# A change to a kernel

A Trainium2 kernel in Tile for eight cores. Each change is traced through the code before it is run; then its result is given, and at the end why.

## The inputs

From the reference program:

~~~python
kernel_name = 'mk_prb_d1_jaxref_r8_9a3f7e'
_drawn_inputs = setup_float32
def setup_float32(seed: int=0):
    np.random.seed(seed)
    _w = jnp.asarray
    def _L0_attn_setup():
        import jax, jax.numpy as jnp
        import numpy as np
        B, S, E, H = (4, 256, 128, 16)
        D = E // H
        def _split_heads(x):
            b, s, _ = x.shape
            return x.reshape(b, s, H, D).transpose(0, 2, 1, 3)
        key = jax.random.key(0)
        ks = jax.random.split(key, 6)
        scale = 1.0 / np.sqrt(E)
        return {'inputs': jax.random.normal(ks[0], (B, S, E), dtype=jnp.float32), 'Wq': jax.random.normal(ks[1], (E, E), dtype=jnp.float32) * scale, 'bq': jnp.zeros((E,), dtype=jnp.float32), 'Wk': jax.random.normal(ks[2], (E, E), dtype=jnp.float32) * scale, 'bk': jnp.zeros((E,), dtype=jnp.float32), 'Wv': jax.random.normal(ks[3], (E, E), dtype=jnp.float32) * scale, 'bv': jnp.zeros((E,), dtype=jnp.float32), 'Wo': jax.random.normal(ks[4], (E, E), dtype=jnp.float32) * scale, 'bo': jnp.zeros((E,), dtype=jnp.float32)}
    _L0_attn_in = _L0_attn_setup()
    def _L0_ffn_setup():
        import jax, jax.numpy as jnp
        import numpy as np
        TOP_K = 2
        key = jax.random.key(0)
        k0, k1, k2, k3, k4 = jax.random.split(key, 5)
        B, S, D, H, E = (4, 256, 128, 256, 8)
        x = jax.random.normal(k0, (B, S, D), dtype=jnp.float32)
        router_w = jax.random.normal(k1, (E, D), dtype=jnp.float32) * D ** (-0.5)
        w_gate = jax.random.normal(k2, (E, D, H), dtype=jnp.float32) * D ** (-0.5)
        w_up = jax.random.normal(k3, (E, D, H), dtype=jnp.float32) * D ** (-0.5)
        w_down = jax.random.normal(k4, (E, H, D), dtype=jnp.float32) * H ** (-0.5)
        return {'x': x, 'router_w': router_w, 'w_gate': w_gate, 'w_up': w_up, 'w_down': w_down}
    _L0_ffn_in = _L0_ffn_setup()
    _d = {'L0_attn_inputs': _L0_attn_in['inputs'], 'L0_attn_Wq': _L0_attn_in['Wq'], 'L0_attn_bq': _L0_attn_in['bq'], 'L0_attn_Wk': _L0_attn_in['Wk'], 'L0_attn_bk': _L0_attn_in['bk'], 'L0_attn_Wv': _L0_attn_in['Wv'], 'L0_attn_bv': _L0_attn_in['bv'], 'L0_attn_Wo': _L0_attn_in['Wo'], 'L0_attn_bo': _L0_attn_in['bo'], 'L0_ffn_router_w': _L0_ffn_in['router_w'], 'L0_ffn_w_gate': _L0_ffn_in['w_gate'], 'L0_ffn_w_up': _L0_ffn_in['w_up'], 'L0_ffn_w_down': _L0_ffn_in['w_down']}
    _x0 = _d['L0_attn_inputs']
    _d['L0_attn_inputs'] = jax.random.normal(jax.random.fold_in(jax.random.key(0), 1), (4, 1024, 128), dtype=_x0.dtype)
    del _x0
    return _d
def setup_float32(seed=0):
    import zlib
    import numpy as np
    out = dict(_drawn_inputs(seed))
    spreads = {'L0_attn_bq': (0.0, 0.8),
     'L0_attn_bk': (0.0, 0.8),
     'L0_attn_bv': (0.0, 0.1),
     'L0_attn_bo': (0.0, 0.1)}
    factors = {}
    for name, (base, spread) in spreads.items():
        noise = np.random.default_rng([zlib.crc32(name.encode()), seed]).standard_normal(out[name].shape)
        drawn = base * np.exp(spread * noise) if base else spread * noise
        out[name] = jnp.asarray(drawn.astype(out[name].dtype))
    for name, factor in factors.items():
        out[name] = (out[name] * factor).astype(out[name].dtype)
    return out
def setup_inputs():
    return {k: jnp.asarray(v).astype(jnp.bfloat16) for k, v in setup_float32(0).items()}
~~~

## The kernel

This version passes the check below.

~~~python
from itertools import zip_longest
import concourse.bass as bass
from concourse import mybir
from concourse.libnrt import (
    PhysicalAddress,
    get_dma_mask_from_physical,
    logical_to_physical_core_id,
)
F32 = mybir.dt.float32
BF16 = mybir.dt.bfloat16
I32 = mybir.dt.int32
ALU = mybir.AluOpType
ACT = mybir.ActivationFunctionType
AX = mybir.AxisListType
SAFE_SCORE = 70.0
def input_shard_spec():
    return {"L0_attn_inputs": (("core_a", "core_b"), "hbm", None)}
def _constants(nc, cp):
    ident = cp.tile([128, 128], BF16, name="ident")
    nc.gpsimd.memset(ident[:], 1.0)
    nc.gpsimd.affine_select(
        out=ident[:], in_=ident[:], compare_op=ALU.is_equal, fill=0.0,
        base=0, pattern=[[-1, 128]], channel_multiplier=1,
    )
    scr = cp.tile([128, 2], F32, name="scr")
    nc.gpsimd.memset(scr[:], 1e-5)
    vext = cp.tile([128, 8, 16, 9], BF16, name="vext")
    nc.gpsimd.memset(vext[:, :, :, 8:9], 1.0)
    recv = cp.tile([128, 8, 512], BF16, name="recv")
    nc.gpsimd.memset(recv[:, 1:8].bitcast(F32), 0.0)
    xnTo = cp.tile([128, 512], BF16, name="xnTo")
    return ident, scr, vext, recv, xnTo
def kernel(tc, ins, outs):
    nc = tc.nc
    out = outs[0]
    x_in = ins["L0_attn_inputs"]
    Wq, Wk, Wv, Wo = (ins["L0_attn_" + n] for n in ("Wq", "Wk", "Wv", "Wo"))
    bq, bk, bv, bo = (ins["L0_attn_" + n] for n in ("bq", "bk", "bv", "bo"))
    rw, wg, wu, wd = (ins["L0_ffn_" + n] for n in ("router_w", "w_gate", "w_up", "w_down"))
    PE, DVE, POOL, SP, ACTE = (
        mybir.EngineType.PE,
        mybir.EngineType.DVE,
        mybir.EngineType.Pool,
        mybir.EngineType.SP,
        mybir.EngineType.Activation,
    )
    INV = 1.0 / (8.0**0.5)
    with (
        tc.sbuf_pool(name="const", bufs=1) as cp,
        tc.sbuf_pool(name="pp", bufs=4) as ppool,
        tc.sbuf_pool(name="hp", bufs=3) as hpool,
        tc.psum_pool(name="ps", bufs=1) as ps,
        tc.psum_pool(name="pw", bufs=1) as pw,
        tc.psum_pool(name="po", bufs=1) as po,
        tc.manual_schedule(),
        tc.collective(
            replica_groups=[list(range(8))],
            shared_outs=[(consts := _constants(nc, cp))[3][:], consts[4][:]], sems=4,
        ) as cc,
    ):
        ident, scr, vext, recv, xnTo = consts
        xs = cp.tile([128, 4, 128], BF16, name="xs")
        x_rows = x_in[0].rearrange("(p j) d -> p j d", j=4)
        nc.sync.dma_start(out=xs[:, 0:2], in_=x_rows[:, 0:2])
        nc.sync.dma_start(out=xs[:, 2:4], in_=x_rows[:, 2:4])
        wqk = cp.tile([128, 2, 128], BF16, name="wqk")
        wg_sb = cp.tile([128, 8, 256], BF16, name="wg_sb")
        nc.sync.dma_start(out=wg_sb[:, 0:4], in_=wg[0:4].rearrange("e d h -> d e h"))
        nc.sync.dma_start(out=wqk[:, 1], in_=Wk[:, :])
        nc.sync.dma_start(out=wqk[:, 0], in_=Wq[:, :])
        bqk = cp.tile([128, 2], BF16, name="bqk")
        nc.sync.dma_start(out=bqk[:, 0:1], in_=bq[:].unsqueeze(1))
        nc.sync.dma_start(out=bqk[:, 1:2], in_=bk[:].unsqueeze(1))
        rw_sb = cp.tile([8, 128], BF16, name="rw_sb")
        nc.sync.dma_start(out=rw_sb[:], in_=rw[:, :])
        nc.sync.dma_start(out=wg_sb[:, 4:8], in_=wg[4:8].rearrange("e d h -> d e h"))
        wvo = cp.tile([128, 2, 128], BF16, name="wvo")
        nc.sync.dma_start(out=wvo[:, 0], in_=Wv[:, :])
        bvo_bc = cp.tile([128, 2, 128], BF16, name="bvo_bc")
        nc.sync.dma_start(out=bvo_bc[:, 0], in_=bv[:].unsqueeze(0).to_broadcast([128, 128]))
        wu_sb = cp.tile([128, 8, 256], BF16, name="wu_sb")
        nc.sync.dma_start(out=bvo_bc[:, 1], in_=bo[:].unsqueeze(0).to_broadcast([128, 128]))
        wd_sb = cp.tile([128, 8, 2, 128], BF16, name="wd_sb")
        ones = cp.tile([128, 512], BF16, name="ones")
        nc.vector.memset(ones[:], 1.0)
        bcol = cp.tile([128, 2], F32, name="bcol")
        nc.scalar.activation(scr[:, 0:1], scr[:, 1:2], ACT.Sqrt)
        idv = ident[:].rearrange("p (g s d) -> p s g d", g=4, s=4)
        km = cp.tile([128, 4], F32, name="km")
        nc.vector.tensor_reduce(out=km[:], in_=idv, axis=AX.XY, op=ALU.add)
        kone = cp.tile([128, 5], F32, name="kone")
        nc.vector.tensor_reduce(out=kone[:, 0:4], in_=idv[:, :, :, 0], axis=AX.X, op=ALU.add)
        nc.vector.tensor_copy(out=kone[:, 4:5], in_=kone[:, 0:1])
        qm = cp.tile([128, 4], F32, name="qm")
        nc.vector.tensor_scalar(
            out=qm[:], in0=kone[:, 1:5], scalar1=-1.0, scalar2=1.0, op0=ALU.mult, op1=ALU.add
        )
        blk = cp.tile([128, 16], F32, name="blk")
        nc.vector.tensor_reduce(
            out=blk[:], in_=ident[:].rearrange("p (h d) -> p h d", d=8), axis=AX.X, op=ALU.add
        )
        warm = ps.tile([128, 2, 512], F32, name="warm", offset=8192)
        for i in range(54):
            nc.tensor.matmul(warm[:, i % 2, 0:64], lhsT=ones[:, 0:128], rhs=ones[:, 0:64], start=True, stop=True)
        stats = cp.tile([128, 4, 6], F32, name="stats")
        mv = cp.tile([128, 4, 2], F32, name="mv")
        rstd = cp.tile([128, 4], F32, name="rstd")
        std = cp.tile([128, 4], F32, name="std")
        xn = cp.tile([128, 4, 128], BF16, name="xn")
        xnTm = cp.tile([128, 512], BF16, name="xnTm")
        xnT = (xnTm, xnTo)
        def ln_stats(a, b):
            for j in range(a, b):
                nc.vector.bn_stats(out=stats[:, j], in_=xs[:, j])
            for j in range(a, b):
                nc.vector.bn_aggr(out=mv[:, j], in_=stats[:, j])
            nc.scalar.activation(std[:, a:b], mv[:, a:b, 1], ACT.Sqrt, bias=scr[:, 1:2])
        def ln_apply(j):
            nc.vector.tensor_scalar(
                out=xn[:, j], in0=xs[:, j], scalar1=mv[:, j, 0:1], scalar2=rstd[:, j : j + 1],
                op0=ALU.subtract, op1=ALU.mult,
            )
        qc = cp.tile([128, 512], BF16, name="qc")
        kc = cp.tile([128, 2, 512], BF16, name="kc")
        qT = cp.tile([128, 4, 512], BF16, name="qT")
        kT = cp.tile([128, 4, 2, 512], BF16, name="kT")
        tg = cp.tile([128, 16, 512], F32, name="tg")
        def xtrans(js, pool, tag):
            tp = pool.tile([128, len(js), 128], BF16, name="tp", tag=tag)
            for i, j in enumerate(js):
                nc.tensor.transpose(tp[:, i], xn[:, j], ident[:])
            return tp
        def proj(i, h, pool, tag):
            w = pool.tile([128, 512], F32, name="w", tag=tag)
            nc.tensor.matmul(w[:], lhsT=wqk[:, i], rhs=xnT[h][:], start=True, stop=True)
            return w
        def wgate(c):
            return wg_sb[:, c // 2, (c % 2) * 128 : (c % 2 + 1) * 128]
        def gate_tanh(c0, nc_, t0, nt, r):
            gp = ps.tile([128, nc_, nt], F32, name="gp", offset=4096 * r)
            for c in range(c0, c0 + nc_):
                nc.tensor.matmul(
                    gp[:, c - c0], lhsT=wgate(c), rhs=xnTm[:, t0 : t0 + nt], start=True, stop=True,
                )
            nc.scalar.activation(tg[:, c0 : c0 + nc_, t0 : t0 + nt], gp[:], ACT.Tanh, scale=0.5)
        def kset(s, h):
            nc.gpsimd.tensor_scalar(
                out=kT[:, s, h], in0=kc[:, h], scalar1=km[:, s : s + 1], scalar2=kone[:, s + 1 : s + 2],
                op0=ALU.mult, op1=ALU.add,
            )
        def qset(s):
            nc.gpsimd.tensor_scalar(
                out=qT[:, s], in0=qc[:], scalar1=qm[:, s : s + 1], scalar2=0.0, op0=ALU.mult, op1=ALU.add
            )
        def bias(dst, w, i, a):
            nc.vector.tensor_scalar(
                out=dst, in0=w[:], scalar1=bcol[:, i : i + 1], scalar2=0.0, op0=ALU.add, op1=ALU.max,
                accum_out=am[:, 0, a : a + 1],
            )
        def lowest(src, a):
            nc.vector.tensor_scalar(
                out=junk[:], in0=src, scalar1=-1.0, scalar2=0.0, op0=ALU.mult, op1=ALU.max,
                accum_out=am[:, 1, a : a + 1],
            )
        def arms():
            for arm in tc.SwitchCoreId([POOL], n=128):
                base = arm.logical - arm.logical % 8
                yield arm, arm.logical % 8, [
                    logical_to_physical_core_id(base + k, arm.node_id_4) % 128 for k in range(8)
                ]
        def swap():
            for arm, r, phys in arms():
                to = PhysicalAddress.from_phys(phys[r ^ 1], node_id=arm.node_id_4)
                cc.remote_dma(
                    xnTo[:], xnTm[:], remote_sem=cc.sems[3], pid=to.pnc, routing_id=to.rid,
                    dma_engine_mask=get_dma_mask_from_physical(phys[r], phys[r ^ 1]),
                )
                cc.wait_entry_barrier(synchronizes=[recv[:], xnTo[:]])
                cc.wait_inc(
                    cc.sems[3], get_dma_mask_from_physical(phys[r ^ 1], phys[r]).bit_count(), acquire=[xnTo[:]]
                )
        def flat(t):
            return t[:].rearrange("p j t -> p (j t)")
        xmT = cp.tile([128, 4, 128], BF16, name="xmT")
        rwT = cp.tile([128, 8], BF16, name="rwT")
        lgc = cp.tile([128, 5, 8], F32, name="lgc")
        lg = cp.tile([128, 4, 8], F32, name="lg")
        mw = cp.tile([128, 4, 8], F32, name="mw")
        mx8 = cp.tile([128, 4, 8], F32, name="mx8")
        rep = cp.tile([128, 4, 8], F32, name="rep")
        sel = cp.tile([128, 4, 8], F32, name="sel")
        th = cp.tile([128, 4, 8], F32, name="th")
        gs = cp.tile([128, 4], F32, name="gs")
        gate = cp.tile([128, 4, 8], BF16, name="gate")
        am = cp.tile([128, 3, 3], F32, name="am")
        junk = cp.tile([128, 512], BF16, name="junk")
        pr = cp.tile([128, 1], F32, name="pr")
        bmax = cp.tile([1, 1], F32, name="bmax")
        okf = cp.tile([1, 1], I32, name="okf")
        def match(j):
            nc.vector.match_replace(out=rep[:, j], in_to_replace=mx8[:, j], in_values=lg[:, j], imm_value=-3.0e38)
        ln_stats(0, 2)
        ln_stats(2, 4)
        nc.gpsimd.tensor_copy(out=bcol[:], in_=bqk[:])
        nc.scalar.activation(scr[:, 0:1], scr[:, 1:2], ACT.Exp)
        nc.vector.reciprocal(rstd[:, 0:2], std[:, 0:2])
        ln_apply(0)
        ln_apply(1)
        nc.vector.reciprocal(rstd[:, 2:4], std[:, 2:4])
        tr = ps.tile([128, 4, 128], BF16, name="tr", offset=0)
        for j in range(4):
            nc.tensor.transpose(tr[:, j], xs[:, j], ident[:])
        ta = xtrans((0, 1), pw, "w")
        ln_apply(2)
        nc.vector.tensor_copy(out=xnTm[:, 0:256], in_=flat(ta))
        ln_apply(3)
        gate_tanh(0, 4, 0, 256, 1)
        tb = xtrans((2, 3), po, "o")
        gate_tanh(4, 4, 0, 256, 2)
        nc.vector.tensor_copy(out=xnTm[:, 256:512], in_=flat(tb))
        nc.vector.tensor_copy(out=xmT[:], in_=tr[:])
        swap()
        ko = proj(1, 0, po, "o")
        cq = proj(0, 0, pw, "w")
        gate_tanh(0, 4, 256, 256, 0)
        bias(kc[:, 0], ko, 1, 1)
        bias(qc[:], cq, 0, 0)
        tw = pw.tile([128, 8], BF16, name="tw", tag="w")
        nc.tensor.transpose(tw[:], rw_sb[:], ident[0:8, 0:8])
        gate_tanh(4, 4, 256, 256, 1)
        nc.scalar.dma_start(out=wu_sb[:], in_=wu[:].rearrange("e d h -> d e h"))
        gate_tanh(8, 2, 0, 512, 2)
        ko = proj(1, 1, po, "o")
        nc.vector.tensor_copy(out=rwT[:], in_=tw[:])
        gate_tanh(10, 2, 0, 512, 0)
        nc.scalar.dma_start(out=wd_sb[:], in_=wd[:].rearrange("e (c p) d -> p e c d", p=128))
        w = pw.tile([128, 5, 8], F32, name="w", tag="w")
        for j in range(4):
            nc.tensor.matmul(w[:, j], lhsT=xmT[:, j], rhs=rwT[:], start=True, stop=True)
        nc.tensor.matmul(w[:, 4], lhsT=ones[:, 0:128], rhs=rwT[:], start=True, stop=True)
        bias(kc[:, 1], ko, 1, 2)
        lowest(kc[:, 0], 1)
        lowest(qc[:], 0)
        lowest(kc[:, 1], 2)
        nc.vector.tensor_tensor(out=am[:, 2], in0=am[:, 0], in1=am[:, 1], op=ALU.max)
        nc.vector.scalar_tensor_tensor(
            out=pr[:], in0=am[:, 2, 1:2], scalar=am[:, 2, 2:3], in1=am[:, 2, 0:1], op0=ALU.max, op1=ALU.mult
        )
        nc.scalar.dma_start(out=wvo[:, 1], in_=Wo[:, :])
        gate_tanh(12, 2, 0, 512, 1)
        gate_tanh(14, 2, 0, 512, 2)
        kset(0, 0)
        qset(0)
        kset(0, 1)
        kset(1, 0)
        qset(1)
        kset(1, 1)
        for s in range(2, 4):
            kset(s, 0)
            qset(s)
            kset(s, 1)
        def churn(at, n):
            nc.tensor.matmul(
                at[:, 0:n], lhsT=ones[:, 0:128], rhs=ones[:, 0:n], start=True, stop=True, skip_group_check=True
            )
        def vproj(h):
            w = (po if h else pw).tile([128, 512], F32, name="w", tag="o" if h else "w")
            for _ in range(3 * h):
                churn(w, 512)
            for j in range(4):
                nc.tensor.matmul(
                    w[:, j * 128 : (j + 1) * 128], lhsT=xnT[h][:, j * 128 : (j + 1) * 128], rhs=wvo[:, 0],
                    start=True, stop=True,
                )
            return w
        bd_ps = po.tile([1, 16], F32, name="bd_ps", tag="o")
        nc.tensor.matmul(bd_ps[:], lhsT=pr[:], rhs=blk[:], start=True, stop=True)
        nc.vector.reduce_max(out=bmax[:], in_=bd_ps[:], axis=AX.X)
        nc.vector.tensor_scalar(out=okf[:], in0=bmax[:], scalar1=SAFE_SCORE / INV, scalar2=None, op0=ALU.is_le)
        nc.vector.tensor_copy(out=lgc[:], in_=w[:])
        nc.vector.tensor_tensor(
            out=mw[:], in0=mv[:, :, 0].unsqueeze(2).to_broadcast([128, 4, 8]),
            in1=lgc[:, 4].unsqueeze(1).to_broadcast([128, 4, 8]), op=ALU.mult,
        )
        nc.vector.tensor_tensor(out=lg[:], in0=lgc[:, 0:4], in1=mw[:], op=ALU.subtract)
        nc.vector.tensor_tensor(
            out=lg[:], in0=lg[:], in1=rstd[:].unsqueeze(2).to_broadcast([128, 4, 8]), op=ALU.mult
        )
        nc.scalar.activation(th[:], lg[:], ACT.Tanh, scale=0.5)
        def vbias(h, w):
            nc.vector.tensor_tensor(
                out=vext[:, 4 * h : 4 * h + 4, :, 0:8],
                in0=w[:].rearrange("p (b h d) -> p b h d", h=16, d=8),
                in1=bvo_bc[:, 0].rearrange("p (h d) -> p h d", d=8).unsqueeze(1).to_broadcast([128, 4, 16, 8]),
                op=ALU.add,
            )
        gT = cp.tile([8, 512], BF16, name="gT")
        gD = nc.dram_tensor("gD", [8, 512], BF16)
        gB = cp.tile([128, 8, 512], BF16, name="gB")
        xge = cp.tile([128, 8, 512], BF16, name="xge")
        xbo = cp.tile([128, 4, 128], F32, name="xbo")
        def gate_bc():
            w = pw.tile([128, 512], F32, name="w", tag="w")
            w = w[0:8]
            for j in range(4):
                nc.tensor.matmul(
                    w[:, j * 128 : (j + 1) * 128], lhsT=gate[:, j], rhs=ident[:], start=True, stop=True
                )
            nc.vector.tensor_copy(out=gT[:], in_=w)
            nc.sync.dma_start(out=gD[:], in_=gT[:])
            for e in range(0, 8, 4):
                nc.sync.dma_start(
                    out=gB[:, e : e + 4], in_=gD[e : e + 4].unsqueeze(0).to_broadcast([128, 4, 512])
                )
            for e in range(8):
                scale_x(e)
            nc.gpsimd.tensor_tensor(
                out=xbo[:], in0=xs[:], in1=bvo_bc[:, 1].unsqueeze(1).to_broadcast([128, 4, 128]), op=ALU.add
            )
        def scale_x(e):
            nc.gpsimd.tensor_tensor(out=xge[:, e], in0=gB[:, e], in1=xnTm[:], op=ALU.mult)
        hT = cp.tile([128, 16, 512], BF16, name="hT")
        def gm(c):
            w = pw.tile([128, 512], F32, name="w", tag="w")
            nc.tensor.matmul(w[:], lhsT=wgate(c), rhs=xnTm[:], start=True, stop=True)
            nc.vector.scalar_tensor_tensor(
                out=hT[:, c], in0=tg[:, c], scalar=1.0, in1=w[:], op0=ALU.add, op1=ALU.mult
            )
        def up(c):
            w = pw.tile([128, 512], F32, name="w", tag="w")
            nc.tensor.matmul(
                w[:], lhsT=wu_sb[:, c // 2, (c % 2) * 128 : (c % 2 + 1) * 128], rhs=xge[:, c // 2],
                start=True, stop=True,
            )
            nc.vector.tensor_tensor(out=hT[:, c], in0=hT[:, c], in1=w[:], op=ALU.mult)
        res = cp.tile([128, 2, 128], F32, name="res")
        accs = []
        def down_mm(out, j, c, start, stop):
            nc.tensor.matmul(
                out, lhsT=hT[:, c, j * 128 : (j + 1) * 128], rhs=wd_sb[:, c // 2, c % 2],
                start=start, stop=stop, skip_group_check=True,
            )
        def down(j, c, start=False):
            if start:
                accs.append(pw.tile([128, 4, 128], F32, name="acc", tag="w"))
            down_mm(accs[0][:, j], j, c, start, False)
        def beside(p):
            return o_ps[p][:, 288:416].unsqueeze(1) if p == 0 else o_ps[p][:, 256:512].rearrange(
                "p (j d) -> p j d", j=2
            )
        def down_o(p, c):
            for i, j in enumerate(((0,), (2, 3))[p]):
                down_mm(beside(p)[:, i], j, c, False, False)
        def down_o_end(p):
            x = xbo[:, (0, 2)[p] : (1, 4)[p]]
            nc.vector.tensor_tensor(out=x, in0=beside(p), in1=x, op=ALU.add)
        pieces = [(slice(0, 2), slice(0, 128)), (slice(2, 4), slice(0, 64)), (slice(2, 4), slice(64, 128))]
        sizes = [256, 128, 128]
        banks = [
            [(p, s, kb, g) for kb in range(k0, k0 + 512 // sizes[p])]
            for p in range(3) for s in range(4) for k0 in range(0, 8, 512 // sizes[p]) for g in range(4)
        ]
        steps = [banks[i : i + 3] for i in range(0, len(banks), 3)]
        NS = len(steps)
        o_ps = {}
        outb = cp.tile([128, 4, 128], BF16, name="outb")
        at = cp.tile([128, 4, 16, 8], BF16, name="at")
        atT = cp.tile([128, 4, 128], BF16, name="atT")
        def scores(k, st=None, extra=0):
            st = st or ps.tile([128, len(steps[k]), 512], F32, name="st", offset=6144 * (k % 2))
            if extra > 0:
                churn(st[:, 0], min(extra, 512))
            for items in zip_longest(*([(u, i, it) for i, it in enumerate(bank)] for u, bank in enumerate(steps[k]))):
                for u, i, (p, s, kb, g) in filter(None, items):
                    tiles, rows = pieces[p]
                    nc.tensor.matmul(
                        st[:, u, i * sizes[p] : (i + 1) * sizes[p]].rearrange("p (j r) -> p j r", j=2),
                        lhsT=kT[32 * g : 32 * g + 32, s, kb // 4, (kb % 4) * 128 : (kb % 4 + 1) * 128],
                        rhs=qT[32 * g : 32 * g + 32, s].rearrange("p (j r) -> p j r", j=4)[:, tiles, rows],
                        start=True, stop=True,
                    )
            return st
        busy = ps.tile([128, 512], F32, name="busy", offset=0)
        for _ in range(3):
            churn(busy, 512)
        ahead_st = [scores(0), ps.tile([128, 3, 512], F32, name="st", offset=6144)]
        ok = nc.values_load(okf[0:1, 0:1], engines=[PE, DVE], min_val=0, max_val=1)
        with tc.If(ok == 0, preferred_fallthrough_block=False):
            for j in range(4):
                nm = hpool.tile([128, 4, 4, 32], BF16, name="nm")
                nc.vector.memset(nm[:], 0.0)
                for h in range(16):
                    g, s = divmod(h, 4)
                    r = 8 * ((s + 1) % 4)
                    sc = ahead_st[h % 2][:, 0:2]
                    for kk in range(2):
                        nc.tensor.matmul(
                            sc[:, kk],
                            lhsT=qT[32 * g : 32 * g + 32, s, j * 128 : (j + 1) * 128],
                            rhs=kT[32 * g : 32 * g + 32, s, kk],
                            start=True, stop=True,
                        )
                    nc.vector.tensor_reduce(
                        out=nm[:, s, g, r : r + 1], in_=sc, axis=AX.XY, op=ALU.max, negate=True,
                    )
                nt = ahead_st[1][:, 2, 0:256].bitcast(BF16).rearrange("p (s t) -> p s t", s=4)
                for s in range(4):
                    nc.tensor.transpose(nt[:, s], nm[:, s].rearrange("p g c -> p (g c)"), ident[:])
                nc.vector.tensor_tensor(
                    out=qT[:, :, j * 128 : (j + 1) * 128], in0=qT[:, :, j * 128 : (j + 1) * 128],
                    in1=nt, op=ALU.add,
                )
            scores(0, ahead_st[0])
        scores(1, ahead_st[1])
        def last_of_two(s, kb, g):
            return s % 2 and kb == 7 and g == 3
        def pvmul(p, s, kb, g, pt):
            nj, j0 = sizes[p] // 128, (0, 2, 3)[p]
            fresh = p not in o_ps
            if fresh:
                o_ps[p] = po.tile([128, 512], F32, name="o_ps", tag="o")
            o4 = o_ps[p][:, 0 : 144 * nj].rearrange("p (j h d) -> p j h d", j=nj, h=16)
            h = 4 * g + s
            for j in range(nj):
                nc.tensor.matmul(
                    o4[:, j, h], lhsT=pt[:, j * 128 : (j + 1) * 128], rhs=vext[:, kb, h],
                    start=fresh, stop=(s == 3 and kb == 7 and g == 3 and j == nj - 1),
                    skip_group_check=True,
                )
                fresh = False
            if last_of_two(s, kb, g):
                o = o_ps[p][:, 0 : 144 * nj].rearrange("p (x f t d) -> p x f t d", f=2, t=2, d=9)[:, :, s // 2]
                a = at[:, j0 : j0 + nj].rearrange("p j h d -> p (j h d)").rearrange(
                    "p (x f t d) -> p x f t d", f=2, t=2, d=8
                )[:, :, s // 2]
                rl = hpool.tile([128, 4 * nj, 2, 1], F32, name="rl")
                nc.vector.reciprocal(rl[:], o[:, :, :, 8:9])
                nc.vector.tensor_tensor(
                    out=a, in0=o[:, :, :, 0:8], in1=rl[:].to_broadcast([128, 4 * nj, 2, 8]), op=ALU.mult
                )
                if p < 2 and s == 3:
                    down_o_end(p)
        def attr(p):
            j0, nj = (0, 2, 3)[p], sizes[p] // 128
            atp = pw.tile([128, nj, 128], BF16, name="atp", tag="w")
            for j in range(nj):
                nc.tensor.transpose(atp[:, j], at[:, j0 + j].rearrange("p h d -> p (h d)"), ident[:])
            nc.vector.tensor_copy(out=atT[:, j0 : j0 + nj], in_=atp[:])
        def finish(p):
            tiles, rows = pieces[p]
            q0, n = (0, 256, 384)[p], sizes[p] // 2
            aT = atT[:].rearrange("p j t -> p (j t)")
            acc = accs[0][rows, tiles]
            for j in range(2):
                nc.tensor.matmul(
                    acc[:, j], lhsT=aT[:, q0 + j * n : q0 + (j + 1) * n], rhs=wvo[:, 1],
                    start=False, stop=False, skip_group_check=True,
                )
            nc.vector.tensor_tensor(out=outb[rows, tiles], in0=acc, in1=xbo[rows, tiles], op=ALU.add)
        rhl = cp.tile([128, 2, 2, 128], BF16, name="rhl")
        def split():
            tiles, rows = pieces[2]
            nc.vector.tensor_tensor(out=res[rows], in0=accs[0][rows, tiles], in1=xbo[rows, tiles], op=ALU.add)
            nc.vector.tensor_copy(out=rhl[rows, 0], in_=res[rows])
            nc.vector.tensor_tensor(out=rhl[rows, 1], in0=res[rows], in1=rhl[rows, 0], op=ALU.subtract)
        def finish_base():
            rows = pieces[2][1]
            last = [ps.tile([128, 128], F32, name="last", offset=4096 + 2048 * j) for j in range(2)]
            for j in range(2):
                for i in range(2):
                    nc.tensor.matmul(
                        last[j][rows], lhsT=ident[rows, rows], rhs=rhl[rows, i, j], start=i == 0, stop=False
                    )
            return last
        def finish_last(last):
            rows = pieces[2][1]
            aT = atT[:].rearrange("p j t -> p (j t)")
            for j in range(2):
                nc.tensor.matmul(
                    last[j][rows], lhsT=aT[:, 384 + j * 64 : 448 + j * 64], rhs=wvo[:, 1],
                    start=False, stop=True,
                )
            nc.vector.tensor_copy(out=outb[rows, 2], in_=last[0][rows])
            nc.scalar.copy(out=outb[rows, 3], in_=last[1][rows])
        ov = out[:].rearrange("b (h p j) d -> p (b h) (j d)", h=2, p=128, j=4)
        def gather(p):
            tiles, rows = pieces[p]
            cols = slice(tiles.start * 128, tiles.stop * 128)
            mine = outb[:].rearrange("p j d -> p (j d)")[rows, cols]
            nc.sync.dma_start(out=ov[rows, 0, cols], in_=mine)
            for arm, r, phys in arms():
                masks = [get_dma_mask_from_physical(phys[k], phys[0]) for k in range(8)]
                if r == 0:
                    cc.wait_inc(
                        cc.sems[p], sum(m.bit_count() for m in masks[1:]), acquire=[recv[rows, :, cols]]
                    )
                else:
                    to = PhysicalAddress.from_phys(phys[0], node_id=arm.node_id_4)
                    cc.remote_dma(
                        recv[rows, r, cols], mine,
                        remote_sem=cc.sems[p], pid=to.pnc, routing_id=to.rid, dma_engine_mask=masks[r],
                    )
            cuts = (64, 112, 128) if p == 2 else (rows.start, rows.stop)
            for lo, hi in zip(cuts, cuts[1:]):
                nc.sync.dma_start(out=ov[lo:hi, 1:8, cols], in_=recv[lo:hi, 1:8, cols])
        def top_two():
            for j in range(4):
                nc.vector.max(out=mx8[:, j], in_=lg[:, j])
            nc.vector.memset(mx8[:, :, 2:8], 3.0e38)
            for j in range(4):
                match(j)
        def gates():
            nc.vector.tensor_scalar(out=th[:], in0=th[:], scalar1=1.0, scalar2=0.5, op0=ALU.add, op1=ALU.mult)
            nc.vector.tensor_tensor(out=sel[:], in0=rep[:], in1=lg[:], op=ALU.not_equal)
            nc.vector.tensor_tensor(out=th[:], in0=th[:], in1=sel[:], op=ALU.mult)
            nc.vector.reduce_sum(out=gs[:], in_=th[:], axis=AX.X)
            nc.vector.tensor_scalar(out=gs[:], in0=gs[:], scalar1=1e-10, scalar2=2.0, op0=ALU.add, op1=ALU.mult)
            nc.vector.reciprocal(gs[:], gs[:])
            nc.vector.tensor_tensor(
                out=gate[:], in0=th[:], in1=gs[:].unsqueeze(2).to_broadcast([128, 4, 8]), op=ALU.mult
            )
        def idle(*ns):
            w = pw.tile([128, 512], F32, name="w", tag="w")
            for n in ns:
                churn(w, n)
        late, early, done = {1: [(gate_bc,)]}, {}, {}
        units = [(gm, c) for c in range(7)] + [(up, c) for c in range(7)] + [(gm, 7), (up, 7)]
        units += [(gm, c) for c in range(8, 16)] + [(up, c) for c in range(8, 16)]
        for k, (f, c) in enumerate(units, 2):
            late[k] = [(f, c)]
            if f is up:
                done[c] = k
        FIRST = k + 1
        late[24].append((attr, 0))
        late[33].append((attr, 1))
        side = []
        for p, ks in enumerate((range(2, 23), range(25, 33))):
            left = list(range(16))
            for k in ks:
                for c in [c for c in left if done[c] + 1 < k][: 1 + p * (k % 2)]:
                    early.setdefault(k, []).append((down_o, p, c))
                    left.remove(c)
            side += [(j, c) for c in left for j in ((0,), (2, 3))[p]]
        side += [(1, c) for c in range(16)]
        side = [(down, j, c, False) for j, c in sorted(side, key=lambda u: (u[0] > 1, u[1]))]
        side[0] = side[0][:3] + (True,)
        cut = [i for i, u in enumerate(side) if u[1] > 1][0]
        side[cut:cut] = [(finish, 0), (gather, 0), "next"]
        side += [(finish, 1), (gather, 1), (split,)]
        spare = {
            k: 832 - sum({gm: 512, up: 512, gate_bc: 512, down_o: 128 + 128 * (a[:1] == [1])}.get(f, 0) for f, *a in late[k] + early.get(k, []))
            for k in range(1, FIRST)
        }
        print(NS, FIRST, len(side), done, {k: len(v) for k, v in early.items()})
        def run(items, budget):
            while items and budget > 0:
                it = items.pop(0)
                if it == "next":
                    return
                it[0](*it[1:])
                budget -= it[0] is down
        top_two()
        gates()
        for h, w in enumerate([vproj(0), vproj(1)]):
            vbias(h, w)
        todo = []
        for k in range(NS):
            st = ahead_st[k]
            n = len(steps[k])
            pt = ppool.tile([128, n, 512], BF16, name="pt", tag="p")
            nc.scalar.activation(pt[:], st[:, 0:n], ACT.Exp, scale=INV)
            if 1 <= k < NS - 1:
                ahead_st.append(scores(k + 1, None, spare.get(k, 0)))
            for f, *a in early.get(k, []):
                f(*a)
            while todo:
                it = todo.pop(0)
                pvmul(*it)
                if last_of_two(*it[1:4]):
                    break
            for u, bank in enumerate(steps[k]):
                for i, it in enumerate(bank):
                    n = sizes[it[0]]
                    todo.append((*it, pt[:, u, i * n : (i + 1) * n]))
            for f, *a in late.get(k, []):
                f(*a)
            if k == NS - 1:
                base = finish_base()
            if k >= FIRST:
                if k < NS - 2 and (not side or type(side[0]) is not tuple or side[0][0] is not down):
                    idle(512)
                run(side, 7)
        assert not side
        for it in todo:
            pvmul(*it)
        attr(2)
        finish_last(base)
        gather(2)
~~~

## The check

Each version is built for the chip and then run in the instruction-level simulator with its race detector on. The run must end, and the outputs must be finite and agree with the reference within bounds. A version can fail by a data race, a semaphore race, a deadlock, NaN or inf, wrong values, a read of memory that it has not written, or a refusal by the build. The simulator fills memory that was never written with NaN and refuses most reads of bytes that still belong to an earlier tile. Tile gives a tile its slot at its first write; tiles of one tag take their slots in the order in which the code first writes them, while other ready work may be reordered; a deadlock over slots is found when the kernel is built.

## Change 1, to the kernel above

~~~diff
--- before.py
+++ after.py
@@ -207,7 +207,7 @@
         ln_apply(0)
         ln_apply(1)
         nc.vector.reciprocal(rstd[:, 2:4], std[:, 2:4])
-        tr = ps.tile([128, 4, 128], BF16, name="tr", offset=0)
+        tr = ps.tile([128, 5, 128], BF16, name="tr", offset=0)
         for j in range(4):
             nc.tensor.transpose(tr[:, j], xs[:, j], ident[:])
         ta = xtrans((0, 1), pw, "w")
@@ -217,21 +217,20 @@
         gate_tanh(0, 4, 0, 256, 1)
         tb = xtrans((2, 3), po, "o")
         gate_tanh(4, 4, 0, 256, 2)
+        nc.tensor.transpose(tr[:, 4, 0:8], rw_sb[:], ident[0:8, 0:8])
         nc.vector.tensor_copy(out=xnTm[:, 256:512], in_=flat(tb))
-        nc.vector.tensor_copy(out=xmT[:], in_=tr[:])
+        nc.vector.tensor_copy(out=xmT[:], in_=tr[:, 0:4])
+        nc.vector.tensor_copy(out=rwT[:], in_=tr[:, 4, 0:8])
         swap()
         ko = proj(1, 0, po, "o")
         cq = proj(0, 0, pw, "w")
         gate_tanh(0, 4, 256, 256, 0)
         bias(kc[:, 0], ko, 1, 1)
         bias(qc[:], cq, 0, 0)
-        tw = pw.tile([128, 8], BF16, name="tw", tag="w")
-        nc.tensor.transpose(tw[:], rw_sb[:], ident[0:8, 0:8])
         gate_tanh(4, 4, 256, 256, 1)
         nc.scalar.dma_start(out=wu_sb[:], in_=wu[:].rearrange("e d h -> d e h"))
         gate_tanh(8, 2, 0, 512, 2)
         ko = proj(1, 1, po, "o")
-        nc.vector.tensor_copy(out=rwT[:], in_=tw[:])
         gate_tanh(10, 2, 0, 512, 0)
         nc.scalar.dma_start(out=wd_sb[:], in_=wd[:].rearrange("e (c p) d -> p e c d", p=128))
         w = pw.tile([128, 5, 8], F32, name="w", tag="w")
@@ -519,20 +518,15 @@
             nc.vector.tensor_tensor(
                 out=gate[:], in0=th[:], in1=gs[:].unsqueeze(2).to_broadcast([128, 4, 8]), op=ALU.mult
             )
-        def idle(*ns):
-            w = pw.tile([128, 512], F32, name="w", tag="w")
-            for n in ns:
-                churn(w, n)
         late, early, done = {1: [(gate_bc,)]}, {}, {}
         units = [(gm, c) for c in range(7)] + [(up, c) for c in range(7)] + [(gm, 7), (up, 7)]
-        units += [(gm, c) for c in range(8, 16)] + [(up, c) for c in range(8, 16)]
+        units += [(gm, c) for c in range(8, 16)] + [(up, c) for c in range(8, 12)] + [(attr, 0)]
+        units += [(up, c) for c in range(12, 16)] + [(attr, 1)]
         for k, (f, c) in enumerate(units, 2):
             late[k] = [(f, c)]
             if f is up:
                 done[c] = k
         FIRST = k + 1
-        late[24].append((attr, 0))
-        late[33].append((attr, 1))
         side = []
         for p, ks in enumerate((range(2, 23), range(25, 33))):
             left = list(range(16))
@@ -559,6 +553,13 @@
                     return
                 it[0](*it[1:])
                 budget -= it[0] is down
+        def soon(items, budget):
+            n = 0
+            for it in items:
+                if it == "next" or n == budget:
+                    break
+                n += it[0] is down
+            return n
         top_two()
         gates()
         for h, w in enumerate([vproj(0), vproj(1)]):
@@ -570,7 +571,7 @@
             pt = ppool.tile([128, n, 512], BF16, name="pt", tag="p")
             nc.scalar.activation(pt[:], st[:, 0:n], ACT.Exp, scale=INV)
             if 1 <= k < NS - 1:
-                ahead_st.append(scores(k + 1, None, spare.get(k, 0)))
+                ahead_st.append(scores(k + 1, None, spare.get(k) or 832 - 128 * soon(side, 8) * (k >= FIRST)))
             for f, *a in early.get(k, []):
                 f(*a)
             while todo:
@@ -587,9 +588,7 @@
             if k == NS - 1:
                 base = finish_base()
             if k >= FIRST:
-                if k < NS - 2 and (not side or type(side[0]) is not tuple or side[0][0] is not down):
-                    idle(512)
-                run(side, 7)
+                run(side, 8)
         assert not side
         for it in todo:
             pvmul(*it)
~~~

### Trace

1. The hunks, in the diff's order.
   - `tr` grows from [128, 4, 128] to [128, 5, 128] BF16 at `ps` offset 0.
   - The router transpose moves into `tr[:, 4, 0:8]`. `xmT` copies `tr[:, 0:4]`, and `rwT` is copied before `swap()`.
   - `tw` (tag "w") and its copy go.
   - `idle` goes. `units` gains two `attr` entries, and the two `late[...].append` lines go.
   - `soon` is added, a pure counter over `side`.
   - The `extra` argument of `scores` becomes `spare.get(k) or 832 - ...`.
   - The `idle(512)` call goes, and `run(side, 7)` becomes `run(side, 8)`.

2. Size and legality of `tr`. Five blocks of 256 B make 1280 B per partition, inside the 2048 B of bank 0. The new output starts at byte 1024 and holds eight adjacent 2-byte elements. The Trainium skill's PSUM page says that a 2-byte transpose writes pairs as 4-byte words, and that aligned pairs of even count land where addressed; that holds here. It also says that such a transpose clears the bank's bits and overwrites, so slots 0 to 3 keep their data. Input [8, 128] with `ident[0:8, 0:8]` gives [128, 8], the old `tw` shape.

3. Who writes before the reads? `tr[:, j]` for j = 0..3 is written by the loop, and `tr[:, 4, 0:8]` by the moved transpose. The copies read only those columns; columns 8 to 127 of slot 4 stay unwritten and unread. `rw_sb` is loaded by the sync DMA queued near the top, and the transpose depends on it. `rwT` has one writer and is read by the five router matmuls later.

4. Can another tile sit on bank 0 while `tr` is live? Between the first `tr` transpose and the `rwT` copy, `gate_tanh` uses r = 1 (bytes 4096 to 8191) and r = 2 (8192 to 12287). The next tile at offset 0 is `gate_tanh(0, 4, 256, 256, 0)`, coded after both copies, so it waits for their release. Neither copy depends on it, so there is no cycle. PE writes slot 4 before any DVE read of the bank in code order, and Tile serializes same-bank pairs of two engines.

5. Tag "w" without `tw`: `ta`, `cq`, the [128, 5, 8] `w`, `vproj(0)`, `gate_bc`, and so on. `cq` is freed by `bias(qc[:], cq, 0, 0)`, coded before the router `w`. The removed copy `rwT <- tw` was only a reader of its own tile. Each successor's predecessor still has a reader ahead of it.

6. The schedule by hand. There are 64 + 32 + 32 = 128 banks, so NS = 43 and step 42 has two banks. `units` has 7 + 7 + 2 + 8 + 4 + 1 + 4 + 1 = 34 entries, k = 2..35, so FIRST = 36.
   - gm 0-6 run at 2-8 and up 0-6 at 9-15; gm 7 is at 16 and up 7 at 17.
   - gm 8-15 run at 18-25 and up 8-11 at 26-29.
   - `attr(0)` is at 30, up 12-15 at 31-34, `attr(1)` at 35.

   Every `late[k]` for 1..35 exists, so `spare` builds without a missing key.

7. Is `at` complete for each `attr`? Piece 0 ends with bank 63 in step 21, multiplied at k = 22, before 30. Piece 1 ends with bank 95, last of step 31, multiplied at k = 32, before 35. `finish(0)` and `finish(1)` come later still.

8. Does the later `done` of up 12-15 change `early`? For p = 0, c = 0..6 go at k = 11..17 and c = 7 at 19. For p = 1, k = 25..32 take 2, 1, 2, 1, 2, 1, 2, 1, which is c = 0..11; c = 11 has done 29 and goes at 32. None reaches c = 12. `o_ps[1]` first exists at k = 23, because step 22 breaks on piece 0's last item, so k = 25 is safe. `early` runs before `pvmul` at 32, so `down_o_end(1)` sees all twelve.

9. `side` therefore holds 8 + 16 = 24 downs, `finish(0)`, `gather(0)`, "next", 8 downs, `finish(1)`, `gather(1)`, `split`. With budget 8:
   - k = 36, 37 and 38 take the 24 downs. The first starts `acc` in "w" after `attr(1)` at 35.
   - k = 39 takes `finish(0)`, `gather(0)` and "next".
   - k = 40 takes the remaining 8 downs.
   - k = 41 takes `finish(1)`, `gather(1)` and `split`.

   `hT[15]` is done at 34, before the first down. Does `finish_base` at k = 42 find `rhl` written? It follows `split` by one step. The assertion on `side` holds.

10. Could "w" be requested while `acc` is live? The removed `idle` was the only user inside that window other than `late` entries, and `late` ends at 35. After the loop, `attr(2)` takes "w" after `split` has read `acc`. No slot cycle remains.

11. Accumulation: only `side[0]` has `start=True`, so the bank's bits are cleared once; other columns overwrite first, then add. `finish(0)` reads `acc` at 39 and PE writes it again at 40; this is the same-bank pair Tile orders. Columns for tiles 0 and 1 get no later matmul.

12. New churns. `spare` values are 832 minus multiples of 128, and since 832 = 6.5 × 128 none is 0, so `or` falls through only for k ≥ 36. There `soon` gives 8 at 36, 37, 38 and 40 (832 - 1024 = -192, no churn), and 0 at 39 and 41 (832, capped to 512). `soon` stops at "next" before indexing it. The churn writes `st[:, 0]` with `start=True`; the score matmuls then overwrite all 512 columns with `start=True`, in PE order as the PSUM page states. Step 42's `st` still has a bank 0 slot.

13. `last` occupies bytes 4096 to 8191; step 42's `st` is at 0 to 4095, and step 41's at 6144 onward was read by the exponential at k = 41. First writes keep that order. The gathers stay in order 0, 1, 2 on their own semaphores, and `gather(1)` at 41 precedes `gather(2)`.

14. No fault was found. The riskiest new access is `finish_base` reading `rhl` with only one step to spare; `run(side, 8)` at k = 41 takes `(split,)`, which closes it. Next is `tr` shared by two uses, closed by the `rwT` copy standing before the next tile at offset 0. The forecast is a pass.

Verdict before the run: it passes the check (chance of passing: 90 in 100).

### Result

The version passed the check.

## Why change 1 passed

A near version deadlocked:

~~~text
concourse.bass_interp.DeadlockException: Deadlock detected!
Tile w_2083 (needed by I-2084, InstMatmult from kernel.py::262) is waiting for a slot of tag 'w' (without tag= or offset=, a tile's tag is its name) of pool 'pw' (bufs=1); all of that tag's slots are held by acc_1974.
If the tiles on a line above must be live at the same time, raise bufs= for their tag or give some of them another tag.
Core 0, ins I-2085, InstMatmult from kernel.py::454 deadlocked waiting for instruction I-2084, InstMatmult from kernel.py::262 to start in instruction I-2085
[cut]
~~~

From that version to this one:

~~~diff
--- before.py
+++ after.py
@@ -519,8 +519,4 @@
                 out=gate[:], in0=th[:], in1=gs[:].unsqueeze(2).to_broadcast([128, 4, 8]), op=ALU.mult
             )
-        def idle(*ns):
-            w = pw.tile([128, 512], F32, name="w", tag="w")
-            for n in ns:
-                churn(w, n)
         late, early, done = {1: [(gate_bc,)]}, {}, {}
         units = [(gm, c) for c in range(7)] + [(up, c) for c in range(7)] + [(gm, 7), (up, 7)]
@@ -558,4 +554,11 @@
                 it[0](*it[1:])
                 budget -= it[0] is down
+        def soon(items, budget):
+            n = 0
+            for it in items:
+                if it == "next" or n == budget:
+                    break
+                n += it[0] is down
+            return n
         top_two()
         gates()
@@ -569,5 +572,5 @@
             nc.scalar.activation(pt[:], st[:, 0:n], ACT.Exp, scale=INV)
             if 1 <= k < NS - 1:
-                ahead_st.append(scores(k + 1, None, spare.get(k, 0)))
+                ahead_st.append(scores(k + 1, None, spare.get(k) or 832 - 128 * soon(side, 8) * (k >= FIRST)))
             for f, *a in early.get(k, []):
                 f(*a)
@@ -586,6 +589,4 @@
                 base = finish_base()
             if k >= FIRST:
-                if k < NS - 2 and (not side or type(side[0]) is not tuple or side[0][0] is not down):
-                    idle(512)
                 run(side, 8)
         assert not side
~~~

The fragile place is tag "w" of pool `pw` while `acc` lives. The error message shows bufs=1, so a later "w" tile gets no slot until `acc`'s last reader, `split`, has run.

There are 24 downs before `(finish, 0)`. With `run(side, 8)` they fill k = 36, 37 and 38 exactly, so at k = 39 the head of `side` is `(finish, 0)`.

In the near version the removed test `side[0][0] is not down` was then true, and 39 < NS - 2 = 41, so `idle(512)` asked for a "w" tile. `acc` was still to be used by `finish(0)`, 8 downs, `finish(1)` and `split`, all coded later, and PE would reach their matmuls only after the `churn` of `idle`. The message states the wait: `w_2083` wants the slot held by `acc_1974`, and I-2085 waits for I-2084. It does not print the step; k = 39 follows from the count.

This version has no `idle` and no call of it. `late` ends at 35, and the next "w" user is `attr(2)`, coded after `split`.

The first kernel had the same call but `run(side, 7)`: 24 = 7 + 7 + 7 + 3, so `finish` and `gather` ran behind downs at k = 37. `side` emptied at k = 39, and `idle` first ran at k = 40, after `split`. The rule comes from the message and the code's order.

On a chip. No chip run of this version is shown, and a pass in the simulator leaves that open.

The trace in hindsight. The forecast was right. Step 10 decided it: it asked whether "w" could be requested while `acc` is live, named the removed `idle` as the only user in that window, and found `attr(2)` behind `split`. The near version's message confirms that reading. Step 9 had the count it rests on: 24 downs over k = 36 to 38, then `finish(0)` alone at the head at k = 39. Step 14 ranked `finish_base` and `tr` as riskiest rather than this slot. The pass settles the doubts about `early`, `rhl` and the shared `tr` for the simulator only.

To carry over. When a per-step budget changes, recount which item heads the list at each step, and check whether a filler tile conditioned on that head shares a one-slot tag with an accumulator that later items still use.
